# A change to a kernel

A Trainium2 kernel in Tile. Each change is traced through the code before it is run; then its result is given, and at the end why.

## The inputs

From the reference program:

~~~python
kernel_name = 'mk_gnn_ffn_d4_gnn_r16_cf23c2'
~~~

The reference program's inputs, by name, type and shape:

~~~text
x: float32 [625, 512]
src: int32 [10000]
dst: int32 [10000]
edge_weight: float32 [10000]
L0_gnn_W: float32 [512, 512]
L0_gnn_b: float32 [512]
L0_ffn_ln1_g: float32 [512]
L0_ffn_ln1_b: float32 [512]
L0_ffn_Wq: float32 [512, 512]
L0_ffn_bq: float32 [512]
L0_ffn_Wk: float32 [512, 512]
L0_ffn_bk: float32 [512]
L0_ffn_Wv: float32 [512, 512]
L0_ffn_bv: float32 [512]
L0_ffn_Wo: float32 [512, 512]
L0_ffn_bo: float32 [512]
L0_ffn_gate_W: float32 [512, 8]
L0_ffn_gate_b: float32 [8]
L0_ffn_W1: float32 [8, 512, 2048]
L0_ffn_b1: float32 [8, 2048]
L0_ffn_W2: float32 [8, 2048, 512]
L0_ffn_b2: float32 [8, 512]
L1_gnn_W: float32 [512, 512]
L1_gnn_b: float32 [512]
L1_ffn_ln_g: float32 [512]
L1_ffn_ln_b: float32 [512]
L1_ffn_wg_group: float32 [512, 4]
L1_ffn_wg_inner: float32 [4, 512, 8]
L1_ffn_W1: float32 [4, 8, 512, 128]
L1_ffn_b1: float32 [4, 8, 128]
L1_ffn_W2: float32 [4, 8, 128, 512]
L1_ffn_b2: float32 [4, 8, 512]
L1_ffn_gln_g: float32 [4, 512]
L1_ffn_gln_b: float32 [4, 512]
L2_gnn_gate_W: float32 [512, 4]
L2_gnn_gate_b: float32 [4]
L2_gnn_Wl: float32 [4, 2, 512, 512]
L2_gnn_bl: float32 [4, 2, 512]
L2_gnn_Wr: float32 [4, 2, 512, 512]
L2_ffn_W_ih: float32 [4, 2048, 512]
L2_ffn_W_hh: float32 [4, 2048, 512]
L2_ffn_b_ih: float32 [4, 2048]
L2_ffn_b_hh: float32 [4, 2048]
L2_ffn_W_sel: float32 [4, 1536]
L2_ffn_b_sel: float32 [4]
L3_gnn_W1: float32 [512, 1024]
L3_gnn_b1: float32 [1024]
L3_gnn_W2: float32 [1024, 512]
L3_gnn_b2: float32 [512]
L3_ffn_pos_w: float32 [512, 1, 3]
L3_ffn_pos_b: float32 [512]
L3_ffn_qkv_w: float32 [1536, 512]
L3_ffn_qkv_b: float32 [1536]
L3_ffn_wo_w: float32 [512, 512]
L3_ffn_wo_b: float32 [512]
~~~

## The kernel

This version passes the check below. Parts that the changes do not touch are left out, as marked.

~~~python
from contextlib import ExitStack
import concourse.bass as bass
import concourse.tile as tile
from concourse import mybir
from concourse.bass import ds
from concourse._compat import with_exitstack
F32 = mybir.dt.float32
F16 = mybir.dt.float16
BF16 = mybir.dt.bfloat16
I32 = mybir.dt.int32
U32 = mybir.dt.uint32
U16 = mybir.dt.uint16
# ... lines 13 to 15 left out
ET = mybir.EngineType
PSUM = bass.MemoryType.PSUM
DRAM = bass.MemoryType.DRAM
N, D, P, NT = 625, 512, 125, 5
KC = D // 128
HALVES = ((0, 313), (313, 312))
EDGES = 10000
EC = EDGES // P
CAP = 32
EPS = 1e-5
NEG = -3.0e38
FAR = -1.0e30
HEADS = 8
STEPS = 25
BLOCKS = N // STEPS
SLOTS = 128
# ... lines 32 to 37 stand in the diff
        nc = tc.nc
        pool = lambda name, bufs, **k: stack.enter_context(tc.tile_pool(name=name, bufs=bufs, **k))
        self.keep = pool("keep", 1)
        self.dram = pool("scratch", 1, space=DRAM)
        self.stack = stack
        self.open_mid("right")
        part = self.keep.tile([128, 1], F32, name="part")
        nc.gpsimd.iota(part, pattern=[[0, 1]], base=0, channel_multiplier=1,
                       allow_small_or_imprecise_dtypes=True)
        self.ident = self.keep.tile([128, 128], F32, name="ident")
        nc.vector.tensor_scalar(self.ident, self.iota[:, :128], part, None, op0=ALU.is_equal)
        self.ones = self.keep.tile([128, 128], F32, name="ones")
        nc.vector.memset(self.ones, 1.0)
        self.graph = {
            k: self.dram.tile([P, NT, N], F32, name=f"graph_{k}") for k in ("weighted", "mean", "sym")
        }
    def open_mid(self, side):
        self.outer, self.smalls, self.inner = (self.stack.enter_context(ExitStack()) for _ in range(3))
# ... lines 56 to 63 left out
    def weight(self, src, a, behind=None):
        t = self.weights.tile([128, 2048], F32, name="w")
        v = t.rearrange("p (a b) -> p a b", a=a)
        if behind is not None:
# ... lines 68 to 130 left out
    def feature_major(self, ps, dst, src, copy=None):
# ... lines 132 to 170 left out
    def aggregate_T(self, ps, dst, m, h):
        for f in range(KC):
            for i, (n0, w) in enumerate(HALVES):
                pa = ps.tile([128, 512], F32, name="pa")
# ... lines 175 to 178 left out
    def linear(self, out, xT, t, w, start=True, stop=True):
# ... lines 180 to 183 left out
    def linear_T(self, out, xT, n0, w, wt, c, start=True, stop=True):
# ... lines 185 to 188 left out
    def attention(self, qT, kT, v, wo, scale, topk, finish):
        nc, tc = self.nc, self.tc
        PAIRS = HEADS // 2
        turns = [(t, c) for t in range(NT) for c in range(PAIRS)]
        with ExitStack() as st:
            E = st.enter_context
            work = E(tc.tile_pool(name="att", bufs=2))
# ... lines 196 to 200 left out
            state = {}
# ... lines 202 to 246 left out
            def transposes(i, x):
                if not x:
                    state[i] = state[i], work.tile([P, 2, NT, P], F32, name="pT")
# ... lines 250 to 261 left out
            def pv(i):
                t, c = turns[i]
                _, pT = state.pop(i)
                if c == 0:
                    state["oT"] = work.tile([128, PAIRS, P], F32, name="oT")
# ... lines 267 to 305 left out
def graph_and_L0_gnn(C):
    nc, tc, I = C.nc, C.tc, C.ins
    W0, W1 = 512, N - 512
    with ExitStack() as st:
        E = st.enter_context
        pool = E(tc.tile_pool(name="g", bufs=1))
        T = lambda shape, name, dtype=F32: pool.tile(shape, dtype, name=name)
# ... lines 313 to 345 left out
        def sort(t):
# ... lines 347 to 363 left out
            def weights():
                half = lambda i, h: parts[:, t, i].bitcast(U16)[:, h::2]
# ... lines 366 to 379 left out
        bias = C.row_bcast(pool, I["L0_gnn_b"], D, "bias")
# ... lines 381 to 390 left out
        with ExitStack() as st2:
# ... lines 392 to 395 left out
            for t in range(NT):
# ... lines 397 to 401 left out
                for c in range(CAP):
                    hd = hot_dst(hot, where[:, t, 1, c:c + 1])
                    hs = one_hots(hot, where[:, t, 0, c:c + 1], [parts[:, t, k, c:c + 1] for k in range(3)], P)
                    for k in range(4):
                        i = min(k, 1)
                        first, last = c == 0 and k < 2, c == CAP - 1 and k in (0, 3)
# ... lines 408 to 456 left out
        ps = E(tc.tile_pool(name="g_ps2", bufs=3, space=PSUM))
        drow, inv, trow, srow = (T([P, N], k) for k in ("drow", "inv", "trow", "srow"))
        m, sym, m0 = (T([P, NT, N], k) for k in ("m", "sym", "m0"))
        xT = T([128, KC, N], "xT")
# ... lines 461 to 507 left out
        C.stats = C.small.tile([P, NT, 6], F32, name="ln_st")
# ... lines 509 to 518 left out
        for n0, w_ in HALVES:
# ... lines 520 to 537 left out
def L0_ffn(C):
    nc, tc, I = C.nc, C.tc, C.ins
    E8, FF = 8, 2048
    W = lambda name: I["L0_ffn_" + name]
    C.ahead = C.stack.enter_context(ExitStack())
    ahead = C.ahead.enter_context(tc.tile_pool(name="ahead", bufs=1))
    with ExitStack() as st:
# ... lines 545 to 549 left out
        loaded = {}
# ... lines 551 to 562 left out
        C.layernorm(xn, C.x, st=C.stats)
        t_tok = pool.tile([P, NT, D], F32, name="t_tok")
        with ExitStack() as st2:
            apool = st2.enter_context(tc.tile_pool(name="aa", bufs=1))
# ... lines 567 to 570 left out
                xT = apool.tile([128, KC, N], F32, name="xT")
# ... lines 572 to 614 left out
        with ExitStack() as st2:
            E2 = st2.enter_context
            rpool = E2(tc.tile_pool(name="a_r", bufs=1))
            R = lambda shape, name: rpool.tile(shape, F32, name=name)
# ... lines 619 to 640 left out
            G = rpool.tile([P, NT, E8 * SLOTS], BF16, name="G")
# ... lines 642 to 646 left out
            with tc.tile_pool(name="a_ps3", bufs=2, space=PSUM) as ps, tc.tile_pool(name="a_at", bufs=1) as work:
# ... lines 648 to 715 left out
            work = E2(tc.tile_pool(name="a_work", bufs=2))
            ps_h = E2(tc.tile_pool(name="a_ps_h", bufs=2, space=PSUM))
            ps_y = E2(tc.tile_pool(name="a_ps_y", bufs=1, space=PSUM))
            ps_o = E2(tc.tile_pool(name="a_ps_o", bufs=1, space=PSUM))
# ... lines 720 to 779 left out
def L0_late(C, pool, tT, sel):
    nc, tc = C.nc, C.tc
    E8 = 8
    W = lambda name: C.ins["L0_ffn_" + name]
    with ExitStack() as st:
# ... lines 785 to 795 left out
                po = ps.tile([P, D], F32, name="po")
# ... lines 797 to 801 left out
        ps_o = E(tc.tile_pool(name="al_ps_o", bufs=1, space=PSUM))
# ... lines 803 to 824 left out
    nc, tc, I = C.nc, C.tc, C.ins
# ... lines 826 to 828 left out
        ps = E(tc.tile_pool(name="b_ps", bufs=2, space=PSUM))
        bias = C.row_bcast(pool, I["L1_gnn_b"], D, "bias")
# ... lines 831 to 833 left out
        xT = pool.tile([128, KC, N], F32, name="xT")
# ... lines 835 to 850 left out
def L1_ffn(C):
    nc, tc, I = C.nc, C.tc, C.ins
    G, EX, NG = 4, 8, 5
    ALL, AT = G * EX, 10
    W = lambda name: I["L1_ffn_" + name]
    with ExitStack() as st:
        E = st.enter_context
        pool = E(tc.tile_pool(name="c", bufs=1))
        R = lambda shape, name: pool.tile(shape, F32, name=name)
        ring = E(tc.tile_pool(name="c_w", bufs=RING))
        parts = [(g, q, n) for g in range(G) for q in range(2) for n in ("W1", "W2")]
        loaded = {}
# ... lines 863 to 880 left out
        C.gate_w = C.small.tile([128, KC, 4], F32, name="gate_w", bufs=1)
# ... lines 882 to 889 left out
        lg = pool.tile([P, NT, NG, EX], F32, name="lg")
        nc.vector.memset(lg, FAR)
        part, offs, beyond = R([128, 1], "part"), R([P, NT, G, 2], "offs"), R([P, 2, NT], "beyond")
        small_iota = dict(allow_small_or_imprecise_dtypes=True)
        nc.gpsimd.iota(part, pattern=[[0, 1]], base=0, channel_multiplier=1, **small_iota)
# ... lines 895 to 903 left out
        before = R([P, P], "before")
# ... lines 905 to 918 left out
        def fetch(e):
            fetched[e] = at_pool.tile([SLOTS, D], F32, name="at_e")
            nc.gpsimd.indirect_dma_start(out=fetched[e], out_offset=None, in_=nodes[:, :],
                                         in_offset=bass.IndirectOffsetOnAxis(ap=who[:, e:e + 1], axis=0))
        with tc.tile_pool(name="c_ps", bufs=2, space=PSUM) as ps, tc.tile_pool(name="c_x", bufs=1) as xpool:
# ... lines 924 to 926 left out
            xT = xpool.tile([128, KC, N], F32, name="xT")
# ... lines 928 to 1012 left out
            late, lj, slot = R([P, 4, NT], "late"), R([P, 2, NT], "lj"), R([P, 4, NT], "slot")
# ... lines 1014 to 1030 left out
        work = E(tc.tile_pool(name="c_work", bufs=3))
        ps_t = E(tc.tile_pool(name="c_ps_t", bufs=2, space=PSUM))
        ps_h = E(tc.tile_pool(name="c_ps_h", bufs=2, space=PSUM))
        ps_y = E(tc.tile_pool(name="c_ps_y", bufs=2, space=PSUM))
        ps_g = E(tc.tile_pool(name="c_ps_g", bufs=2, space=PSUM))
        zb = [work.tile([P, NT, D], F32, name="zb", bufs=1), z]
        def inputs(i):
            t, what = divmod(i, 3)
            cols = slice(t * P, (t + 1) * P)
            po = ps_g.tile([P, D], F32, name="pg")
# ... lines 1041 to 1048 left out
        state = {}
        def places(e):
# ... lines 1051 to 1054 left out
            state[e] = work.tile([128, KC, SLOTS], F32, name="xg", bufs=2)
# ... lines 1056 to 1058 left out
        def first(e):
# ... lines 1060 to 1065 left out
            state[e] = work.tile([128, SLOTS], F32, name="hid")
# ... lines 1067 to 1122 left out
def L1_late(C, zT, tf, ss, b1, made):
    nc, tc = C.nc, C.tc
    G, EX = 4, 8
    W = lambda name: C.ins["L1_ffn_" + name]
    with ExitStack() as st:
# ... lines 1128 to 1136 left out
        ps_o = E(tc.tile_pool(name="cl_ps_o", bufs=2, space=PSUM))
        out = pool.tile([P, NT, D], F32, name="out")
        for g in range(G):
            nc.vector.memset(out, 0.0)
            for ex in range(EX):
# ... lines 1142 to 1150 left out
                for t in range(NT):
                    po = ps_o.tile([P, D], F32, name="po")
# ... lines 1153 to 1155 left out
def L2_gnn(C):
    nc, tc, I = C.nc, C.tc, C.ins
    EX = 4
    W = lambda name: I["L2_gnn_" + name]
    with ExitStack() as st:
# ... lines 1161 to 1165 left out
        xT = pool.tile([128, KC, N], F32, name="xT")
# ... lines 1167 to 1193 left out
        work = E(tc.tile_pool(name="d_work", bufs=2))
        ps_h = E(tc.tile_pool(name="d_ps_h", bufs=3, space=PSUM))
        ps_o = E(tc.tile_pool(name="d_ps_o", bufs=4, space=PSUM))
        for e in range(EX):
            wl, wr = (C.weight(W(n)[e, 0].rearrange("(k p) n -> p k n", p=128), KC) for n in ("Wl", "Wr"))
            hT = work.tile([128, KC, N], F32, name="hT")
            for c in range(KC):
                for n0, w in HALVES:
                    ph = ps_h.tile([128, 512], F32, name="ph")
                    C.linear_T(ph[:, :w], aT, n0, w, wl, c, stop=False)
                    C.linear_T(ph[:, :w], xT, n0, w, wr, c, start=False)
                    nc.scalar.activation(hT[:, c, n0:n0 + w], ph[:, :w], AF.Relu,
                                         bias=bl[:, e * 8 + c:e * 8 + c + 1])
# ... lines 1207 to 1209 left out
            for t in range(NT):
                po = ps_o.tile([P, D], F32, name="po")
                C.linear(po, hT, t, wl)
                C.copy(t, hw[:, t], po)
            for t in range(NT):
                po = ps_o.tile([P, D], F32, name="po")
                C.linear(po, hT, t, wr, stop=False)
                C.aggregate(po, m, t, hw, start=False)
                y = work.tile([P, D], F32, name="y")
                nc.vector.tensor_add(y, po, b1[:P])
                nc.scalar.activation(y, y, AF.Relu, scale=gate[:, t, e:e + 1])
# ... lines 1221 to 1223 left out
                    nc.vector.tensor_add(C.x[:, t], C.x[:, t], y)
                    C.seen(t)
def L2_ffn(C):
    nc, tc, I = C.nc, C.tc, C.ins
# ... lines 1228 to 1235 stand in the diff
        E = st.enter_context
        px = E(tc.tile_pool(name="e_px", bufs=1, space=PSUM))
        kept = [px.tile([P, D], F32, name=f"x{t}") for t in range(NT - 1)]
        st1 = E(ExitStack())
        pool = st1.enter_context(tc.tile_pool(name="e", bufs=1))
        wp = [pool.tile([128, KC, 3, 4, 3, 128], BF16, name=f"wp{e}") for e in range(S)]
        def load_whh(dst, e, g, s0, n):
            q = ORDER[g]
            nc.sync.dma_start(dst, W("WhhT")[:, e, s0:s0 + n, q * D:(q + 1) * D])
        def split(raw, e, g, s0, s):
            part = lambda i: wp[e][:, s0 + s, i, :, g].rearrange("p j (u r) -> p u j r", r=32)
# ... lines 1247 to 1249 left out
            nc.scalar.copy(part(0), left)
            nc.vector.tensor_tensor(left, left, part(0), ALU.subtract)
            nc.scalar.copy(part(1), left)
            nc.vector.tensor_tensor(part(2), left, part(1), ALU.subtract)
        halves = [(e, g, s0) for e in range(S) for g in range(3) for s0 in (0, 2)]
        with ExitStack() as st2:
            E2 = st2.enter_context
            p2 = E2(tc.tile_pool(name="e_in", bufs=1))
            xT = p2.tile([128, KC, N], F32, name="xT")
            x4d = C.dram.tile([P, D], F32, name="x4d")
            with tc.tile_pool(name="e_ps", bufs=2, space=PSUM) as ps:
                for t in range(NT - 1):
                    nc.scalar.copy(kept[t], C.x[:, t])
# ... lines 1263 to 1268 stand in the diff
            praw = st4.enter_context(tc.tile_pool(name="e_raw", bufs=2, side="right"))
            pgt = E2(tc.tile_pool(name="e_gt", bufs=2))
            st3 = E2(ExitStack())
            ps = st3.enter_context(tc.tile_pool(name="e_ps1", bufs=2, space=PSUM))
            wx = p2.tile([128, KC, 8], F32, name="wx")
            nc.scalar.dma_start(wx, W("WselT")[:, 8:12])
            wsel = pool.tile([128, 2, 4, 8], F32, name="wsel")
            nc.scalar.dma_start(wsel.rearrange("p a s e -> p (a s) e"), W("WselT")[:, 0:8])
            near = p2.tile([128, 2, 4, S], BF16, name="near")
            nc.vector.tensor_scalar_mul(near, wsel[:, :, :, :S], 0.5)
            nc.vector.tensor_scalar_mul(wsel[:, 1], wsel[:, 1], 0.5)
            b = praw.tile([64, 2, 128], F32, name="raw")
            for i, name in enumerate(("b_ih", "b_hh")):
                nc.scalar.dma_start(b[:, i], W(name))
            nc.vector.tensor_add(b[:, 0], b[:, 0], b[:, 1])
            bsel = p2.tile([128, 1], F32, name="bsel")
# ... lines 1285 to 1287 left out
            rl = pgt.tile([128, HALVES[0][1], 4], F32, name="gt").rearrange("p n c -> p (n c)")
            rows, less = rl[:S, :N + 1], rl[:S, N + 1:2 * N + 1]
            nc.vector.memset(rows[:, 0:1], 0.0)
            for n0, n in HALVES:
                pt = ps.tile([128, 512], F32, name="pt")
                for k in range(KC):
                    nc.tensor.matmul(pt[:S, :n], wx[:, k, :S], xT[:, k, n0:n0 + n], start=k == 0, stop=k == KC - 1)
                nc.vector.tensor_copy(rows[:, 1 + n0:1 + n0 + n], pt[:S, :n])
            nc.vector.scalar_tensor_tensor(less, rows[:, :N], -KEPT, rows[:, 1:], op0=ALU.mult, op1=ALU.add)
            spread = praw.tile([S, 128], F32, name="raw")
            nc.gpsimd.memset(spread, 0.0)
            for e in range(S):
                nc.vector.tensor_copy(spread[:, 32 * e:32 * e + S], C.ident[:S, :S])
            drive = p2.tile([128, N], BF16, name="drive")
            for n0, n in HALVES:
                pt = ps.tile([128, 512], F32, name="pt")
                nc.tensor.matmul(pt[:, :n], spread, less[:, n0:n0 + n], start=True, stop=True)
# ... lines 1305 to 1311 stand in the diff
            lx = pgt.tile([128, HALVES[0][1], 4], F32, name="gt").rearrange("p n c -> p (n c)")[:S, :N + 1]
            nc.vector.tensor_scalar(lx[:, :N], rows[:, 1:], bsel[:S], None, op0=ALU.add)
            nc.vector.memset(lx[:, 0:1], FAR)
            nc.vector.memset(lx[0:1, 0:1], 0.0)
            nc.vector.memset(lx[:, N:], 0.0)
            nc.scalar.dma_start(xl, lx)
# ... lines 1318 to 1320 left out
            ahead, wo = [], [None] * S
            def load(upto):
                while len(ahead) < upto:
                    turn = len(ahead)
                    if turn < 4 * S:
                        q = ORDER[TURNS[turn % 4]]
                        ahead.append(C.weight(W("WihT")[turn // 4, :, q * 512:(q + 1) * 512].rearrange("(k p) n -> p k n", p=128), KC))
                    else:
                        e = turn - 4 * S
                        wo[e] = C.weights.tile([128, 2048], F32, name="w").rearrange("p (k n) -> p k n", k=KC)
                        load_whh(wo[e], e, 3, 0, KC)
                        ahead.append(None)
            cell = p2.tile([128, N, 4], BF16, name="cell")
            def driven(g, gt, n0, n):
                c, x = cell[:, n0:n0 + n], gt[:, :n]
# ... lines 1336 to 1348 stand in the diff
                n = min(n, N - 1 - n0)
                for s in range(4):
                    nc.tensor.matmul(pg[at, :n], near[:, i, s], cell[:, n0:n0 + n, s], start=s == 0, stop=s == 3)
                to = drive[at, n0 + 1:n0 + 1 + n]
                nc.vector.tensor_tensor(to, pg[at, :n], to, ALU.add)
            def bases():
                base = pgt.tile([128, HALVES[0][1], 4], F32, name="gt").rearrange("p n c -> p (n c)")[:, :N + 1]
                nc.vector.tensor_scalar(base[:, :N], drive, bsel, None, op0=ALU.add)
                nc.vector.memset(base[:, N:], 0.0)
# ... lines 1358 to 1376 stand in the diff
                            for k in range(KC):
                                nc.tensor.matmul(pg[:, :n], w[:, k, s * 128:(s + 1) * 128], xT[:, k, n0:n0 + n],
                                                 start=k == 0, stop=k == KC - 1)
                            c = (e * 4 + q) * 4 + s
                            if s % 2:
                                nc.scalar.activation(gt[:, :n, s], pg[:, :n], AF.Identity, scale=2.0 if g == 2 else 1.0,
                                                     bias=(bias_2 if g == 2 else bias)[:, c:c + 1])
                            elif g == 2:
# ... lines 1385 to 1415 stand in the diff
        kept.append(C.x[:, NT - 1])
        with tc.tile_pool(name="e_ps4", bufs=3, space=PSUM) as ps:
            for t in range(NT):
                pt = ps.tile([P, D], F32, name="pt")
                for s in range(KC):
                    nc.tensor.transpose(pt[:, s * 128:(s + 1) * 128], hist[:, 1 + t * P:1 + (t + 1) * P, s], C.ident)
                if t < NT - 1:
                    nc.scalar.copy(C.x[:, t], kept[t])
                    kept[t] = C.x[:, t]
# ... lines 1425 to 1431 stand in the diff
    gxb = [t_([128, S * 4, STEPS, 4], f"gxb{i}") for i in range(2)]
    xlb = [t_([1, S, STEPS + 1], f"xlb{i}") for i in range(2)]
    xvb = [t_([S, S, STEPS + 1], f"xvb{i}") for i in range(2)]
    xrow = t_([1, 8], "xrow")
    gl, gm, gi = t_([S, 8], "gl"), t_([S, 8], "gm"), t_([S, 8], "gi", U32)
    left = t_([128, KC, 2 * GAP + 1], "left")
    hT, r1, r2 = (left[:, :, k * GAP] for k in range(3))
    upper = left.bitcast(BF16)[:, :, 1::2]
    col = t_([128, 16, 3 * GAP + 1], "col")
    ga, go = t_([128, 12], "ga"), t_([128, 4], "go")
    act4, so = t_([128, 4, 4], "act4"), t_([128, 4], "so")
    c2 = act4[:, 3]
    prod = t_([128, 2, 4], "prod")
# ... lines 1445 to 1457 stand in the diff
    ones = C.ones[0:1, 0:S]
    late = "g x a ta b tb ga ifg o to ao pr c so th".split()
    early = "lg mx ix gl gm gs h r hb".split()
    sem = {k: nc.alloc_semaphore(f"lstm_{k}") for k in late + early}
    nums = [getattr(v, "num", v) for v in sem.values()]
    assert nums == list(range(nums[0], nums[0] + len(nums))), nums
    late, early = range(nums[0], nums[len(late)]), range(nums[len(late)], nums[-1] + 1)
# ... lines 1465 to 1488 stand in the diff
                    pool.wait_ge(sem["lg"], 1)
                    pool.sem_clear(late)
                    for k in ("go", "ga0", "cl"):
                        pool.sem_inc(sem[k])
                    pool.wait_ge(sem["ga"], 1)
                    pool.sem_clear(early)
# ... lines 1495 to 1510 stand in the diff
                    m.then_inc(sem["lg"])
                def gates(e, out, gs, k):
                    s, i = divmod(k, 3)
                    for j in range(4):
                        m = pe.matmul(out[32 * j:32 * j + 2 * GAP + 1], upper[:, s],
                                      wp[e][:, s, i, j, gs[0]:gs[1]].rearrange("p g n -> p (g n)"), start=k == 0, stop=k == 11,
                                      skip_group_check=True)
                        yield m
                def opened(e, ss):
                    for s in ss:
                        for j in range(4):
                            m = pe.matmul(po[32 * j:32 * j + 1].rearrange("p (u r) -> p u r", r=32), left[:, s, 0:1],
                                          wo[e][:, s].rearrange("p (u j r) -> p j u r", u=4, j=4)[:, j],
                                          start=s == 0, stop=s == KC - 1, skip_group_check=True)
                    return m
                def tree(reg, k, to):
                    pe.br_lt(reg, 2, on_true=name(k + "01"), on_false=name(k + "23"))
                    with body(k + "01"):
                        pe.br_lt(reg, 1, on_true=name(to(0)), on_false=name(to(1)))
                    yield
                    with body(k + "23"):
                        pe.br_lt(reg, 3, on_true=name(to(2)), on_false=name(to(3)))
                    yield
                def guessed(e):
                    with body(f"guess{e}"):
                        logits()
                        pe.br(name(f"first{e}"))
                    with body(f"first{e}"):
                        opened(e, (0,))
                        pe.wait_ge(sem["hb"], 1)
                        for k in range(10):
                            list(gates(e, pa, (0, 2), k))
                        pe.wait_ge(sem["ix"], 1)
                        pe.reg_load(cell, ix[0:1, 0:1])
                        pe.br_eq(cell, e, on_true=name(f"rest{e}"), on_false=name("missed"))
                    with body(f"rest{e}"):
                        pe.wait_ge(sem["cl"], 1).then_inc(sem["cl"], -1)
                        for k in (10, 11):
                            ms = list(gates(e, pa, (0, 2), k))
                        ms[-1].then_inc(sem["a"])
# ... lines 1551 to 1578 stand in the diff
                    if u == STEPS - 1 and b < BLOCKS - 2:
                        m.then_inc(free[b % 2][1])
                    act.wait_ge(sem["ga"], 2)
                    act.activation(act4[:, 0:3].rearrange("p g s -> p (g s)"), ga, AF.Tanh, scale=0.5).then_inc(sem["ifg"])
                    act.wait_ge(sem["ao"], 1)
# ... lines 1584 to 1589 stand in the diff
                dve.memset(gi.bitcast(F32), 0.0).then_inc(sem["g"])
                dve.tensor_copy(xrow[:, :S], xlb[0][:, :, 0]).then_inc(sem["x"])
                dve.memset(c2, 0.0).then_inc(sem["c"])
                dve.memset(so, 0.0).then_inc(sem["so"])
                wait("so")
# ... lines 1595 to 1601 stand in the diff
                        dve.tensor_tensor(hT, th, so, ALU.mult).then_inc(sem["h"])
                        wait("h")
                        dve.tensor_tensor(r1, hT, upper[:, :, 0], ALU.subtract).then_inc(sem["r"])
                        wait("r")
                        dve.tensor_tensor(r2, r1, upper[:, :, GAP], ALU.subtract).then_inc(sem["hb"])
                        wait("lg")
                        dve.max(mx, lg).then_inc(sem["mx"])
                        dve.scalar_tensor_tensor(gl[:, :S], lg[:, :S], KEPT, xvb[b % 2][:, :, ds(u + 1, 1)].rearrange("p i u -> p (i u)"),
                                                 op0=ALU.mult, op1=ALU.add).then_inc(sem["gl"])
                        wait("mx")
                        dve.max_index(ix, mx, lg).then_inc(sem["ix"])
# ... lines 1613 to 1618 left out
                        cell = nc.values_load(ix[0:1, 0:1], engines=(ET.DVE,), min_val=0, max_val=S - 1,
                                              skip_runtime_bounds_check_because="the argmax of four")
                        dve.tensor_copy(col[:, :, 3 * GAP], gxs[:, ds(cell, 1), :, ds(u, 1), :].rearrange("p a g u c -> p (a g) (u c)")
# ... lines 1622 to 1624 left out
                        dve.transpose(col[:, :8, :32], pa.rearrange("p (b r) -> p b r", r=32)).then_inc(sem["ta"])
# ... lines 1626 to 1628 left out
                        dve.transpose(col[:, 8:12, :32], pb.rearrange("p (b r) -> p b r", r=32)).then_inc(sem["tb"])
# ... lines 1630 to 1632 left out
                        dve.transpose(col[:, 12:, :32], po.rearrange("p (s r) -> p s r", r=32)).then_inc(sem["to"])
                        wait("ce").then_inc(sem["ce"], -1)
                        wait("ifg")
                        dve.scalar_tensor_tensor(prod, act4[:, 0:2], 1.0, act4[:, 2:4], op0=ALU.add, op1=ALU.mult
                                                 ).then_inc(sem["pr"])
                        wait("to")
                        dve.tensor_tensor(go, col[:, 12:, 0], col[:, 12:, 3 * GAP], ALU.add).then_inc(sem["ao"])
                        wait("pr")
                        dve.scalar_tensor_tensor(c2, prod[:, 1], 0.5, prod[:, 0], op0=ALU.mult, op1=ALU.add
                                                 ).then_inc(sem["c"])
                    if b < BLOCKS - 2:
                        dve.sem_inc(free[b % 2][0])
# ... lines 1645 to 1651 stand in the diff
    W = lambda name: I["L3_gnn_" + name]
    K2 = 8
    with ExitStack() as st:
        E = st.enter_context
        pool = E(tc.tile_pool(name="f", bufs=1))
        ps = E(tc.tile_pool(name="f_ps", bufs=2, space=PSUM))
# ... lines 1658 to 1660 left out
        part = lambda n, j: (W(n)[:, j * 512:(j + 1) * 512] if n == "W1" else W(n)[j * 512:(j + 1) * 512, :]
                             ).rearrange("(k p) n -> p k n", p=128)
        w1 = [C.weight(part("W1", j), KC, xn[0:1, NT - 1, 0:1]) for j in range(2)]
        w2 = [C.weight(part("W2", 0), KC, xn[0:1, NT - 1, 0:1])]
# ... lines 1665 to 1669 left out
        for j in range(2):
            for c in range(4):
                for n0, w in HALVES:
                    ph = ps.tile([128, 512], F32, name="pa")
                    C.linear_T(ph[:, :w], aT, n0, w, w1[j], c)
                    nc.scalar.activation(hT[:, j * 4 + c, n0:n0 + w], ph[:, :w], AF.Relu,
                                         bias=b1[:, j * 4 + c:j * 4 + c + 1])
        w2.append(C.weight(part("W2", 1), KC))
        hw = pool.tile([P, NT, D], F32, name="hw")
        for t in range(NT):
            po = ps.tile([P, D], F32, name="po")
            C.linear(po, hT[:, 0:4], t, w2[0], stop=False)
            C.linear(po, hT[:, 4:8], t, w2[1], start=False)
            C.copy(t, hw[:, t], po)
        for t in range(NT):
            po = ps.tile([P, D], F32, name="po")
            C.aggregate(po, m, t, hw)
            y = pool.tile([P, D], F32, name="y", bufs=2)
            nc.vector.tensor_add(y, po, b2[:P])
            nc.vector.scalar_tensor_tensor(C.x[:, t], y, 0.0, C.x[:, t], op0=ALU.max, op1=ALU.add)
            C.seen(t)
def L3_ffn(C):
    nc, tc, I = C.nc, C.tc, C.ins
    W = lambda name: I["L3_ffn_" + name]
    with ExitStack() as st:
# ... lines 1695 to 1699 left out
        with tc.tile_pool(name="h_ps", bufs=2, space=PSUM) as ps:
# ... lines 1701 to 1705 left out
            xT = pool.tile([128, KC, N], F32, name="xT")
# ... lines 1707 to 1709 left out
            pb = C.columns(pool, ps, W("pos_b").rearrange("(k p) -> k p", p=128), KC, "pb")
# ... lines 1711 to 1720 left out
            for j, dst in enumerate((qT, kT)):
                w = C.weight(W("qkv_wT")[:, j * 512:(j + 1) * 512].rearrange("(k p) n -> p k n", p=128), KC)
                for c in range(KC):
                    for n0, n in HALVES:
                        pq = ps.tile([128, 512], F32, name="pq")
                        C.linear_T(pq[:, :n], yT, n0, n, w, c)
                        nc.scalar.activation(dst[:, c, n0:n0 + n], pq[:, :n], AF.Identity,
                                             bias=col[:, j * 4 + c:j * 4 + c + 1])
# ... lines 1729 to 1736 left out
        def finish(t, out):
            for half in range(2):
                part = C.x[:, t, half * 256:(half + 1) * 256]
# ... lines 1740 to 1745 left out
    C = Ctx(tc, ins, out, ctx)
    for phase in PHASES:
        phase(C)
def laid_out(inputs):
    import numpy as np
    a = {k: np.asarray(v) for k, v in inputs.items()}
    put = lambda name, v: a.__setitem__(name, np.ascontiguousarray(v))
# ... lines 1753 to 1781 left out
~~~

## The check

Each version is built for the chip and then run in the instruction-level simulator with its race detector on. The run must end, and the outputs must be finite and agree with the reference within bounds. A version can fail by a data race, a semaphore race, a deadlock, NaN or inf, wrong values, a read of memory that it has not written, or a refusal by the build. The simulator fills memory that was never written with NaN and refuses most reads of bytes that still belong to an earlier tile. Tile gives a tile its slot at its first write; tiles of one tag take their slots in the order in which the code first writes them, while other ready work may be reordered; a deadlock over slots is found when the kernel is built.

## Change 1, to the kernel above

~~~diff
--- before.py
+++ after.py
@@ -32,6 +32,9 @@
 RING = 6
 GAP = 11
 KEPT = 0.45
+BEFORE = 7 * STEPS
+BEHIND = (N - BEFORE) // 3
+LATER = tuple((c, e, g, s, k) for c in range(3) for e in range(4) for g in (1, 3) for s in range(KC) for k in range(KC))
 class Ctx:
     def __init__(self, tc, ins, out, stack):
         self.tc, self.nc, self.ins, self.out = tc, tc.nc, ins, out
@@ -1228,8 +1231,9 @@
     S = 4
     W = lambda name: I["L2_ffn_" + name]
     ORDER = (0, 1, 3, 2)
-    TURNS = (0, 2, 3, 1)
+    TURNS = (0, 2, 1, 3)
     gx = C.dram.tile([S, 4, 128, N * 4], F32, name="gx")
+    xTd = C.dram.tile([KC, 128, N], F32, name="xTd")
     xl = C.dram.tile([S, N + 1], F32, name="xl")
     xv = C.dram.tile([S, S, N + 1], F32, name="xv")
     with ExitStack() as st:
@@ -1263,6 +1267,7 @@
                 nc.scalar.dma_start(x4d, C.x[:, NT - 1])
                 C.normed(C.x)
                 C.feature_major(ps, xT, C.x)
+            nc.sync.dma_start(xTd.rearrange("k p n -> p k n"), xT)
             C.inner.close()
             C.smalls.close()
             st4 = E(ExitStack())
@@ -1305,7 +1310,7 @@
                 nc.vector.tensor_copy(drive[:, n0:n0 + n], pt[:, :n])
             pt = ps.tile([128, 512], F32, name="pt")
             nc.tensor.transpose(pt[:, :64], b[:, 0], C.ident[:64, :64])
-            bias = p2.tile([128, 64], F32, name="bias")
+            bias = pool.tile([128, 64], F32, name="bias")
             nc.vector.tensor_copy(bias, pt[:, :64])
             bias_2 = p2.tile([128, 64], F32, name="bias_2")
             nc.vector.tensor_scalar_mul(bias_2, bias, 2.0)
@@ -1336,13 +1341,11 @@
                 if g == 0:
                     nc.scalar.activation(c, x, AF.Tanh, scale=0.5)
                     return
-                if g == 3:
-                    nc.scalar.activation(c, c, AF.Tanh, scale=0.5)
                 nc.scalar.activation(x, x, AF.Tanh, scale=0.5)
-                if g == 2:
-                    nc.vector.scalar_tensor_tensor(c, c, 1.0, x, op0=ALU.add, op1=ALU.mult)
-                else:
-                    nc.vector.scalar_tensor_tensor(c, x, 1.0, c, op0=ALU.add, op1=ALU.mult)
+                nc.vector.scalar_tensor_tensor(c, c, 1.0, x, op0=ALU.add, op1=ALU.mult)
+            def bent(n0, n):
+                c = cell[:, n0:n0 + n]
+                nc.scalar.activation(c, c, AF.Tanh, scale=0.5)
             def share(e, i, n0, n):
                 pg = ps.tile([128, 512], F32, name="pg")
                 at = slice(32 * e, 32 * e + S)
@@ -1358,19 +1361,29 @@
                 for e in range(S):
                     nc.scalar.dma_start(xv[e], base[32 * e:32 * e + S])
             waiting = []
+            def turned():
+                nonlocal waiting
+                due, waiting = waiting, []
+                for f, *then in due:
+                    f()
+                    if then:
+                        waiting.append(tuple(then))
+            taken = 0
             load(1)
             for e in range(S):
                 for r, g in enumerate(TURNS):
                     q = ORDER[g]
                     turn = e * 4 + r
                     w = ahead[turn]
+                    whole = g in (0, 2)
                     pieces = []
-                    for half in halves[turn * 2:turn * 2 + 2]:
+                    for half in halves[taken:taken + (3 if whole else 1)]:
                         raw = praw.tile([128, 2, D], F32, name="raw")
                         load_whh(raw, *half, 2)
                         pieces += [(raw, *half, s) for s in range(2)]
+                    taken += len(pieces) // 2
                     load(turn + 3)
-                    for n0, n in HALVES:
+                    for n0, n in HALVES if whole else ((0, BEFORE),):
                         gt = pgt.tile([128, HALVES[0][1], 4], F32, name="gt")
                         for s in range(4):
                             pg = ps.tile([128, 512], F32, name="pg")
@@ -1385,31 +1398,31 @@
                                 nc.vector.tensor_scalar(gt[:, :n, s], pg[:, :n], bias[:, c:c + 1], 2.0, op0=ALU.add, op1=ALU.mult)
                             else:
                                 nc.vector.tensor_scalar(gt[:, :n, s], pg[:, :n], bias[:, c:c + 1], None, op0=ALU.add)
-                            if s % 2 and pieces:
+                            if pieces and (s % 2 or (whole and s)):
                                 split(*pieces.pop(0))
-                            if s == 2:
-                                due, waiting = waiting, []
-                                for f, then in due:
-                                    f()
-                                    waiting += then
-                        part = {2: 1, 3: 0}.get(g)
-                        then = [] if part is None else [(lambda a=(e, part, n0, n): share(*a), [(bases, [])] if n0 and turn == 4 * S - 2 else [])]
-                        if g != 1:
-                            waiting.append((lambda a=(g, gt, n0, n): driven(*a), then))
+                            if s == 2 or (not whole and s != 1 and e == S - 1):
+                                turned()
+                        if g == 0:
+                            waiting.append((lambda a=(g, gt, n0, n): driven(*a),))
+                        elif whole:
+                            waiting.append((lambda a=(g, gt, n0, n): driven(*a), lambda a=(e, 1, n0, n): share(*a),
+                                            lambda a=(n0, n): bent(*a), lambda a=(e, 0, n0, n): share(*a))
+                                           + ((bases,) if e == S - 1 and n0 else ()))
                         nc.sync.dma_start(gx[e, g, :, n0 * 4:(n0 + n) * 4], gt[:, :n].rearrange("p n c -> p (n c)"))
-                    if len(halves) == 2 * turn + 2:
+                    assert not pieces
+                    if taken == len(halves) and wo[3] is None:
                         st4.close()
                         last = E(tc.tile_pool(name="e_wo", bufs=1, side="right"))
                         wo[3] = last.tile([128, KC, D], F32, name="wo3")
                         load_whh(wo[3], 3, 3, 0, KC)
-            for f, _ in waiting:
-                f()
+            while waiting:
+                turned()
             load(4 * S + 3)
             outer = C.outer
         hist = E(tc.tile_pool(name="e_hist2", bufs=1, side="right")).tile([128, N + 1, KC], F32, name="hist")
         state = st1.enter_context(tc.tile_pool(name="e_state", bufs=1))
         with tc.tile_pool(name="e_ps3", bufs=1, space=PSUM) as ps:
-            recurrence(C, state, ps, wp, wo, wsel, gx, xl, xv, hist)
+            recurrence(C, state, ps, wp, wo, wsel, gx, xl, xv, hist, xTd, W("WihT"), bias, ORDER)
         st1.close()
         C.open_mid("left")
         nc.sync.dma_start(C.x[:, NT - 1], x4d)
@@ -1425,7 +1438,7 @@
                 nc.vector.tensor_add(C.x[:, t], kept[t], pt)
                 C.seen(t)
     outer.close()
-def recurrence(C, pool, ps, wp, wo, wsel, gx, xl, xv, hist):
+def recurrence(C, pool, ps, wp, wo, wsel, gx, xl, xv, hist, xTd, wih, bias, order):
     nc, tc = C.nc, C.tc
     S = 4
     t_ = lambda shape, name, dtype=F32: pool.tile(shape, dtype, name=name)
@@ -1445,13 +1458,16 @@
     th = t_([128, 4], "th")
     mx, ix = t_([S, 8], "mx"), t_([S, 8], "ix", U32)
     pa = ps.tile([128, 256], F32, name="pa")
-    pb = ps.tile([128, 128], F32, name="pb")
+    pbl = ps.tile([128, 256], F32, name="pb")
+    pb, lg = pbl[:, :128], pbl[0:S, 128:136]
     po = ps.tile([128, 128], F32, name="po")
-    spare = ps.tile([128, 512], F32, name="spare")
-    lg = spare[0:S, 0:8]
+    acc = ps.tile([128, 512], F32, name="acc")
+    later = acc[:, :BEHIND]
+    wslot, xslot = t_([128, 128], "wslot"), t_([128, BEHIND], "xslot")
+    stage = t_([128, BEHIND, 4], "stage")
     nc.vector.memset(left, 0.0)
     nc.vector.memset(act4, 0.0)
-    for t in (pa, pb, po):
+    for t in (pa, pbl, po, acc):
         nc.vector.memset(t, 0.0)
     nc.vector.memset(xrow, FAR)
     nc.vector.memset(gl, FAR)
@@ -1465,24 +1481,64 @@
     for k in ("cl", "go", "ga0", "ce"):
         sem[k] = nc.alloc_semaphore(f"lstm_{k}")
     loaded = [nc.alloc_semaphore(f"lstm_dma{i}") for i in range(2)]
+    slot, used, out, kept = (nc.alloc_semaphore(f"lstm_{k}") for k in ("slot", "used", "out", "kept"))
     free = [[nc.alloc_semaphore(f"lstm_free_{k}{i}") for k in ("dve", "act")] for i in range(2)]
     def fetch(b):
-        return (nc.sync.dma_start(gxb[b % 2].rearrange("p a u c -> p a (u c)"),
-                                  gx[:, :, :, b * STEPS * 4:(b + 1) * STEPS * 4].rearrange("s q p f -> p (s q) f")),
-                nc.sync.dma_start(xvb[b % 2], xv[:, :, b * STEPS:(b + 1) * STEPS + 1]),
-                nc.sync.dma_start(xlb[b % 2], xl[:, b * STEPS:(b + 1) * STEPS + 1].rearrange("(o i) n -> o i n", o=1)))
-    fetch(0)
+        for a in (0, 2):
+            yield nc.sync.dma_start(gxb[b % 2][:, 4 * a:4 * a + 8].rearrange("p a u c -> p a (u c)"),
+                                    gx[a:a + 2, :, :, b * STEPS * 4:(b + 1) * STEPS * 4].rearrange("s q p f -> p (s q) f"))
+        yield nc.sync.dma_start(xvb[b % 2], xv[:, :, b * STEPS:(b + 1) * STEPS + 1])
+        yield nc.sync.dma_start(xlb[b % 2], xl[:, b * STEPS:(b + 1) * STEPS + 1].rearrange("(o i) n -> o i n", o=1))
+    list(fetch(0))
     nc.scalar.activation(th[0:1, 0:1], C.ones[0:1, 0:1], AF.Tanh)
     with tc.tile_critical():
         with nc.Block() as block:
             @block.sync
             def _(sync):
-                for b in range(1, BLOCKS):
+                def block_of(b):
                     if b >= 2:
                         for f in free[b % 2]:
                             sync.wait_ge(f, b // 2)
+                    if b * STEPS >= BEFORE:
+                        sync.wait_ge(kept, 32 * 8 * ((b * STEPS - BEFORE) // BEHIND + 1))
                     for d in fetch(b):
                         d.then_inc(loaded[b % 2], 16)
+                        yield
+                def bring(j):
+                    c, e, g, s, k = LATER[j]
+                    q = order[g]
+                    nc.sync.dma_start(wslot, wih[e, k * 128:(k + 1) * 128, q * 512 + s * 128:q * 512 + (s + 1) * 128]).then_inc(slot, 16)
+                    n0 = BEFORE + c * BEHIND
+                    nc.sync.dma_start(xslot, xTd[k, :, n0:n0 + BEHIND]).then_inc(slot, 16)
+                def put(j):
+                    c, e, g, s, k = LATER[j]
+                    n0 = BEFORE + c * BEHIND
+                    for p in (0, 64):
+                        nc.sync.dma_start(gx[e, g, p:p + 64, n0 * 4:(n0 + BEHIND) * 4],
+                                          stage[p:p + 64].rearrange("p n c -> p (n c)")).then_inc(kept, 16)
+                        yield
+                bring(0)
+                sync.sem_inc(slot)
+                after = list(block_of(1)) and []
+                for n in range(len(LATER)):
+                    sync.wait_ge(used, n + 1)
+                    if n + 1 < len(LATER):
+                        bring(n + 1)
+                    b, u = divmod(n, STEPS)
+                    if u == 1 and b:
+                        after.append(block_of(b + 1))
+                    if after and next(after[0], True):
+                        after.pop(0)
+                    if n % 4 == 3:
+                        sync.wait_ge(out, (n + 1) // 2)
+                    if n % 16 == 15:
+                        after.insert(0, put(n))
+                    if n + 1 < len(LATER):
+                        sync.sem_inc(slot)
+                for a in after:
+                    list(a)
+                for b in range((len(LATER) - 2) // STEPS + 2, BLOCKS):
+                    list(block_of(b))
             @block.gpsimd
             def _(pool):
                 with pool.Fori(0, N):
@@ -1495,16 +1551,17 @@
                     pool.sem_inc(sem["ce"])
             @block.tensor
             def _(pe):
-                name = lambda k: f"lstm_pe_{k}"
+                loop = 0
+                name = lambda k: f"lstm_pe{loop}_{k}"
                 body = lambda k: nc.body(name(k), valid_engines=[ET.PE])
                 cell = pe.alloc_register("lstm_cell")
                 guess = pe.alloc_register("lstm_guess")
                 def logits():
-                    pe.wait_ge(sem["x"], 1)
-                    pe.matmul(lg, ones, xrow, start=True, stop=False)
                     pe.wait_ge(sem["c"], 1)
                     for s in range(KC):
-                        pe.matmul(lg, c2[:, s:s + 1].to_broadcast([128, S]), wsel[:, 1, s], start=False, stop=False)
+                        pe.matmul(lg, c2[:, s:s + 1].to_broadcast([128, S]), wsel[:, 1, s], start=s == 0, stop=False)
+                    pe.wait_ge(sem["x"], 1)
+                    pe.matmul(lg, ones, xrow, start=False, stop=False)
                     pe.wait_ge(sem["h"], 1)
                     for s in range(KC):
                         m = pe.matmul(lg, hT[:, s:s + 1].to_broadcast([128, S]), wsel[:, 0, s], start=False, stop=s == KC - 1)
@@ -1551,28 +1608,37 @@
                         for k in range(12):
                             ms = list(gates(e, pb, (2, 3), k))
                         ms[-1].then_inc(sem["b"])
-                        opened(e, range(1, KC)).then_inc(sem["o"])
-                        pe.matmul(spare[:, 128:384], C.ident, wo[0][:, 0, :256], start=True, stop=True)
+                        if loop:
+                            opened(e, range(1, KC)).then_inc(sem["o"])
+                            pe.matmul(acc[:, :256], C.ident, wo[0][:, 0, :256], start=True, stop=True)
+                        else:
+                            opened(e, (1,))
+                            pe.sem_inc(slot, -33)
+                            opened(e, (2, 3)).then_inc(sem["o"])
+                            pe.wait_ge(slot, 33)
+                            pe.matmul(later, wslot, xslot, start=False, stop=True, skip_group_check=True).then_inc(used)
                         pe.wait_ge(sem["g"], 1)
                         pe.reg_load(guess, gi[e:e + 1, 0:1])
                         pe.br(name("next"))
                 pe.wait_ge(sem["g"], 1)
                 pe.reg_load(guess, gi[0:1, 0:1])
-                with pe.Fori(0, N):
-                    for half in enumerate(tree(guess, "guess", lambda e: f"guess{e}")):
-                        for e in (2 * half[0], 2 * half[0] + 1):
-                            guessed(e)
-                    with body("missed"):
-                        again = tree(cell, "again", lambda e: f"first{e}")
+                pe.sem_inc(slot, 33)
+                for loop, turns in enumerate((len(LATER), N - len(LATER))):
+                    with pe.Fori(0, turns):
+                        for half in enumerate(tree(guess, "guess", lambda e: f"guess{e}")):
+                            for e in (2 * half[0], 2 * half[0] + 1):
+                                guessed(e)
+                        with body("missed"):
+                            again = tree(cell, "again", lambda e: f"first{e}")
+                            next(again)
                         next(again)
-                    next(again)
-                    nc.switch_bb(name("next"))
+                        nc.switch_bb(name("next"))
             @block.scalar
             def _(act):
                 for n in range(N):
                     b, u = divmod(n, STEPS)
                     if b and not u:
-                        act.wait_ge(loaded[b % 2], 48 * ((b + 1) // 2))
+                        act.wait_ge(loaded[b % 2], 64 * ((b + 1) // 2))
                     act.wait_ge(sem["ga0"], 1).then_inc(sem["ga0"], -1)
                     act.copy(xrow[:, :S], xlb[b % 2][:, :, u + 1]).then_inc(sem["x"])
                     m = act.copy(hist[:, n], hT)
@@ -1584,6 +1650,15 @@
                     act.activation(so, go, AF.Sigmoid).then_inc(sem["so"])
                     act.wait_ge(sem["c"], 1)
                     act.activation(th, c2, AF.Tanh, scale=0.5).then_inc(sem["th"])
+                    if n < len(LATER) and n % 4 == 3:
+                        c, e, g, s, k = LATER[n]
+                        if n >= 16 and s == 0:
+                            act.wait_ge(kept, 32 * (n // 16))
+                        act.wait_ge(used, n + 1)
+                        q = (e * 4 + order[g]) * 4 + s
+                        act.activation(stage[:, :, s], later, AF.Identity, bias=bias[:, q:q + 1]).then_inc(out)
+                        act.wait_ge(out, 2 * (n // 4) + 1)
+                        act.activation(later, C.ones[:, 0:1].to_broadcast([128, BEHIND]), AF.Copy, scale=0.0).then_inc(out)
             @block.vector
             def _(dve):
                 wait = lambda k, n=1: dve.wait_ge(sem[k], n)
@@ -1595,7 +1670,7 @@
                 dve.memset(th, 0.0).then_inc(sem["th"])
                 for b in range(BLOCKS):
                     if b:
-                        dve.wait_ge(loaded[b % 2], 48 * ((b + 1) // 2))
+                        dve.wait_ge(loaded[b % 2], 64 * ((b + 1) // 2))
                     gxs = gxb[b % 2].rearrange("p (e g) u c -> p e g u c", e=S)
                     with dve.Fori(0, STEPS) as u:
                         wait("th")
@@ -1645,7 +1720,7 @@
                 wait("th")
                 dve.tensor_tensor(hist[:, N], th, so, ALU.mult)
         nc.gpsimd.drain()
-        for k in list(sem.values()) + loaded + free[0] + free[1]:
+        for k in list(sem.values()) + loaded + free[0] + free[1] + [slot, used, out, kept]:
             nc.gpsimd.sem_clear(k)
 def L3_gnn(C):
     nc, tc, I = C.nc, C.tc, C.ins
~~~

### Trace

1. The diff, in order.
- Constants: `BEFORE`=175, `BEHIND`=150, `LATER` has 3·4·2·4·4=384 tuples.
- `TURNS` becomes (0,2,1,3). New DRAM tile `xTd`, stored from `xT`.
- `bias` moves from p2 to `pool`.
- `driven` loses g==3. New `bent`, `turned`, `taken`. Gates 1 and 3 are projected for 175 columns only. Three `raw` loads now fall in a whole turn.
- `recurrence` takes four more operands. `lg` moves into bank `pb`. `acc` replaces `spare`. New `wslot`, `xslot`, `stage`.
- New semaphores `slot`, `used`, `out`, `kept`. `fetch` has four DMAs. The sync program is rewritten.
- PE: logits reordered, two `Fori` loops (384 and 241), a `later` matmul in the first and the filler in the second.
- ACT empties `later` on every fourth step. Thresholds 48 become 64. Final clears are extended.

2. Splits. `halves` has 24 entries, and `taken` goes 3,6,7,8 per expert, so 24 is reached at e=2, g=3. A whole turn has 6 pieces, popped at s=1,2,3 of two halves. A short turn has 2, popped at s=1,3. `assert not pieces` holds. At e=3 the slices are empty and `wo[3] is None` stops a second close. The third `raw` waits for one of two slots, whose release needs only splits of the first raw. Those splits do not depend on the third load, so no slot cycle is seen.

3. Deferred calls. For e<3: g0H1 runs driven(H0); g2H0 runs driven(H1); g2H1 runs B0.driven; g1 runs B0.share1 and B1.driven; g3 runs B0.bent and B1.share1; the next g0H0 runs B0.share0 and B1.bent; g0H1 runs B1.share0 beside the new driven on columns 0..312, which do not overlap 313 onward. Each `gt` is used by `driven` before its slot comes round. At e=3 the calls at s=0,2,3 bring `bases` to g3, s=2. Its `gt` slot is the one g1 used, whose last reader is a DMA. The approximation drops gate 3, but it feeds only `xv`, hence `gl` and the guess. A bad guess goes through `missed`, so values stand.

4. SBUF during the recurrence, in bytes with 32-byte padding: wp 147456, wsel 256, bias 256, hist 10016, wo3 8192, part/ident/ones 1056. State was about 17472 and grows by 512+608+2400. With three weight tiles (24576) the sum is about 212800 against about 208 KiB. The number of weight buffers and the home of `iota` are in left-out lines, so this total cannot be formed for certain. A risk stays open.

5. PSUM banks: four `kept` plus pa, pbl, po, acc is eight, as before. Does `lg` collide with `pb` in one bank? `pb` gates begin after PE waits `ix`, which DVE posts after its reads of `lg`. Next-step logits write `lg` after `pe.wait_ge(sem["c"], 1)`, and DVE posts `c` after the `tb` transpose. The x matmul was moved behind that wait. `start=s == 0` clears bits in quadrant 0 of the bank only when no `pb` group is open. This closes.

6. `slot`. PE adds 33 first; sync brings 32+1. Step 0: 66, then -33, then `wait_ge(slot, 33)` needs both DMAs and the sync increment. `bring(n+1)` follows `used` ≥ n+1, so a wait never meets a later load's increments. Middle step 200 repeats this, and at step 383 no further increment is made. No overwrite of `wslot` or `xslot` is possible before the reading matmul completes.

7. Accumulation in `later`. `acc` is memset to 0 and every `later` matmul in the first loop has start=False. The Trainium skill's PSUM page says accumulating onto zero and overwriting agree on trn2. ACT rezeroes with Copy, scale 0.0, from finite ones. Within ACT, the zeroing waits for `out` ≥ 2·(n//4)+1, after the read. For n=3 sync waits `out` ≥ 2 before releasing slot, so PE step 4 is ordered behind the zeroing. The same holds at n=127 (64) and n=379 (190).

8. `stage` and `kept`. put(15) issues its DMAs at n=16 and 17, and ACT at n=19 (s=0) waits 32. Chunk 0 ends at put(127), giving 256. Block 7 is fetched at n=151 with a wait of 256, and ACT's n=131 wait for 256 precedes the zeroing that sync awaits before put(143). Block 13 at n=301 needs 512, block 19 needs 768 = 24·32. Block 12 reads up to column 324, inside chunk 0. Bias index `(e*4+order[g])*4+s` matches the earlier formula.

9. Blocks. `block_of(b+1)` is appended at n=25b+1, the last at n=376 for block 16; the tail starts at 382//25+2=17. Four DMAs give 64 per block, matching both waits. `list(block_of(1)) and []` gives an empty list. No hang appears.

10. The change of loops. Is PE step 384 ordered behind ACT's work of n=383? PE in loop 1 runs `pe.matmul(acc[:, :256], C.ident, wo[0][:, 0, :256], start=True, stop=True)`, covering columns 0..149 of `later`. ACT at n=383 reads `later` after `used` ≥ 384, then writes zeros, both after its `th` activation. Sync does wait `out` ≥ 192 there, but `if n + 1 < len(LATER)` is false, so nothing is passed on, and PE in loop 1 waits on no `slot` anyway.

11. Indirect paths for that pair. Before its filler, PE step 384 waits c, x, h, hb, ix, cl. `x` comes from ACT's copy early in iteration 383. `h` and `hb` come from DVE after `th` of 383, issued before the emptying. `c` and `ix` are DVE's; `cl` is Pool's after `lg`. ACT's next increments, from iteration 384, reach PE through `x` at step 385, too late. `loaded` is not involved until step 400. Nothing orders the filler with ACT's read and zeroing. In practice the many gate matmuls probably run longer than the two activations, so values may come out right. The pair is nevertheless unordered, on one bank in all quadrants, and the skill's PSUM page requires a semaphore guard there.

12. Weighing. The protocols inside the first loop close. The fault that is present on every run is the unordered pair at step 384, PE's filler write to `acc` against ACT's read and zeroing of `later`. Second is the SBUF total, which cannot be settled and would come first if it failed. Guess quality changes only speed. The forecast is a data race reported at the handover from the first PE loop to the second.

Verdict before the run: it fails with a data race (chance of passing: 30 in 100).

### Result

The version failed with a data race.

~~~text
PsumBankConflict: PSUM bank conflict (core 0): PE WRITE(acc_17689) and the earlier Activation WRITE(acc_17689) both use PSUM bank 7, partitions 0-31, and nothing orders them: the earlier instruction is Activation instruction #3268 and engine PE is only synchronized with Activation instructions through #3266.
Prior Instruction I-24558 : ACT Activation wait:S[lstm_out]>=191 out=[dt.float32@acc_17689_set:[[512, 128], [1, 150]]] in=[dt.float32@ones_76_set:[[128, 128], [0, 150]], 0, 0, 0] func=ActivationFunctionType.Copy  update:S[lstm_out]++1
Current Instruction I-20670 :  PE Matmult out=[dt.float32@acc_17689_set:[[512, 128], [1, 256]]] in=[dt.float32@w_17560_set:[[2048, 128], [1, 256]], dt.float32@ident_74_set:[[128, 128], [1, 128]]] start_tensor_calc=True stop_tensor_calc=True tile_size=(128, 128) tile_position=(0, 0) 
~~~

## Why change 1 failed

Another version passed the same check. Against the failing version:

~~~diff
--- before.py
+++ after.py
@@ -1624,6 +1624,8 @@
                 pe.reg_load(guess, gi[0:1, 0:1])
                 pe.sem_inc(slot, 33)
                 for loop, turns in enumerate((len(LATER), N - len(LATER))):
+                    if loop:
+                        pe.wait_ge(out, len(LATER) // 2)
                     with pe.Fori(0, turns):
                         for half in enumerate(tree(guess, "guess", lambda e: f"guess{e}")):
                             for e in (2 * half[0], 2 * half[0] + 1):
~~~

In the first PE loop, `pe.wait_ge(slot, 33)` guards each write to `later`. For n%4==3, sync first waits `out` ≥ (n+1)//2, so PE's next write follows ACT's zeroing. At n=383 sync waits 192, but `if n + 1 < len(LATER)` is false. The second loop waits on no `slot`; its filler, `pe.matmul(acc[:, :256], C.ident, wo[0][:, 0, :256], start=True, stop=True)`, writes the bank of `later`.

ACT at n=383 posts `th`, reads `later`, then zeroes it after waiting `out` ≥ 2·95+1=191, the printed wait. PE step 384 learns of ACT through `h` and `hb`, which follow that `th`. The message says PE is synchronized through #3266, while the zeroing is #3268. The message's rule is that two engines using one PSUM bank must be ordered; the Trainium skill's PSUM page asks for the same semaphore guard.

ACT posts `out` 96·2=192 times, so `pe.wait_ge(out, len(LATER) // 2)` waits for the last zeroing. This is a cure. Formerly the filler wrote `spare`, which no ACT instruction in the printed lines touched.

On a chip the page describes a collision error and wrong or dropped data if the accesses overlap. Many gate matmuls come first, so overlap is timing-dependent; not run.

The trace in hindsight. Steps 10 and 11 decided it: the last `slot` hand-over is skipped, and `x`, `h` and `hb` reach back only as far as ACT's `th` of iteration 383. The message names that pair, the zeroing against the filler. The `slot`, `kept` and block counts, the 96·2=192 total and the 212800-byte sum recount as written. Step 4's open space doubt rested on left-out lines; the build of both versions settles that everything fits. The passing version also supports steps 2, 3 and 6 to 9 in the simulator. Step 11's remark that the gate matmuls probably outlast the activations is a guess, not run.

To carry over. When a loop is split and its second part drops a per-step handshake but still writes the shared PSUM bank, check that the last release of the first part is waited for at the handover, above all where the final increment is skipped.
